# A change to a kernel

A Trainium2 kernel in raw Bass. Each change is traced through the code before it is run; then its result is given, and at the end why.

## The inputs

The reference program's inputs, by name, type and shape:

~~~text
x: float32 [4, 512, 512]
ctx_1024: float32 [4, 512, 256]
mask_BxS2_bf1: bool [4, 512]
L0_attn_Wq_w: float32 [512, 512]
L0_attn_Wq_b: float32 [512]
L0_attn_Wk_w: float32 [32, 512]
L0_attn_Wk_b: float32 [32]
L0_attn_Wv_w: float32 [32, 512]
L0_attn_Wv_b: float32 [32]
L0_xattn_Wq: float32 [128, 256]
L0_xattn_bq: float32 [128]
L0_xattn_Wk: float32 [128, 256]
L0_xattn_bk: float32 [128]
L0_ffn_gate_up_packed: int32 [2816, 64]
L0_ffn_gate_up_scales: float16 [4, 2816]
L0_ffn_down_packed: int32 [512, 176]
L0_ffn_down_scales: float16 [11, 512]
L1_attn_Wqkv_w: float32 [1536, 512]
L1_attn_Wqkv_b: float32 [1536]
L1_attn_out_w: float32 [512, 512]
L1_attn_out_b: float32 [512]
L1_xattn_Wq: float32 [512, 2048]
L1_xattn_Wk: float32 [256, 1024]
L1_xattn_Wv: float32 [256, 1024]
L1_xattn_Wo: float32 [2048, 512]
L1_ffn_Wr: float32 [32, 512]
L1_ffn_U: float32 [32, 512, 16]
L1_ffn_V: float32 [32, 16, 512]
L1_ffn_attr: float32 [32, 32]
L1_ffn_Wa: float32 [1, 32]
~~~

## The kernel

This version passes the check below. Parts that the changes do not touch are left out, as marked.

~~~python
from contextlib import ExitStack
import concourse.bass as bass
from concourse import mybir
P = 128
F32 = mybir.dt.float32
F32R = mybir.dt.float32r
BF16 = mybir.dt.bfloat16
F16 = mybir.dt.float16
I32 = mybir.dt.int32
U32 = mybir.dt.uint32
U8 = mybir.dt.uint8
ALU = mybir.AluOpType
ACT = mybir.ActivationFunctionType
AX = mybir.AxisListType
B, S, D = 4, 512, 512
QT = S // P
T = B * QT
KC = D // P
TOK = B * S
NH, HD = 16, 32
# ... lines 21 to 61 left out
def weight_prep(st, name, loads, jobs, fills=()):
    nc = st.nc
    loaded, filled, turned, hi_done, lo_done = st.sems("w_loaded", "w_filled", "w_turned", "w_hi", "w_lo")
    with ExitStack() as stack:
        sb, ps = tensors(nc, stack)
        bank = ps(f"{name}_banks", [P, 2, 512])
        with nc.Block() as block:
            @block.sync
            def _(sp):
                if fills:
                    sp.wait_ge(filled, len(fills))
                for dst, src in loads:
                    sp.dma_start(dst, src, allow_slow_non_contiguous=dst.shape[-1] <= 16).then_inc(loaded, 16)
# ... lines 75 to 79 left out
            def _(pe):
                pe.wait_ge(loaded, 16 * len(loads))
# ... lines 82 to 118 left out
def norm_stats(st, dve, std_ready, var_ready, chain, bn, mv):
# ... lines 120 to 128 left out
    link(dve.tensor_tensor(mv[:, 0, :], mean_e, mean_o, ALU.add))
    link(dve.tensor_tensor(mv[:, 5, :], mean_e, mean_o, ALU.subtract))
    link(dve.tensor_tensor(mv[:, 6, :], m2_e, m2_o, ALU.add))
    link(dve.tensor_tensor(mv[:, 5, :], mv[:, 5, :], mv[:, 5, :], ALU.mult))
    link(dve.tensor_scalar(mv[:, 6, :], mv[:, 6, :], 1.0 / D, 1e-5, ALU.mult, ALU.add))
    dve.scalar_tensor_tensor(mv[:, 1, :], mv[:, 5, :], 0.25, mv[:, 6, :], ALU.mult, ALU.add).then_inc(var_ready, 1)
# ... lines 135 to 137 left out
def norm_to_features(st, name, source=None):
# ... lines 139 to 141 left out
    with ExitStack() as stack:
# ... lines 143 to 147 left out
        with nc.Block() as block:
            @block.vector
            def _(dve):
# ... lines 151 to 153 left out
                def normalise(t, s):
                    dve.wait_ge(bank_free, t + 1)
                    if source is None:
                        dve.tensor_scalar(xn[s][:], st.x[:, t, :], mv[:, 3, bass.ds(t, 1)], mv[:, 4, bass.ds(t, 1)],
                                          ALU.mult, ALU.add).then_inc(xn_ready, 1)
                    else:
                        dve.tensor_copy(xn[s][:], source[:, t, :]).then_inc(xn_ready, 1)
                def take_lo(t, s):
                    dve.wait_ge(hi_done, t + 1)
                    dve.tensor_tensor(st.xT_lo[:, :, bass.ds(t * P, P)], bank[s][:],
                                      st.xT_hi[:, :, bass.ds(t * P, P)].bitcast(F32), ALU.subtract)\
                        .then_inc(bank_free, 1)
                normalise(0, 0)
                with dve.Fori(0, T // 2 - 1) as j:
                    for s in range(2):
                        normalise(2 * j + s + 1, 1 - s)
                        take_lo(2 * j + s, s)
                normalise(T - 1, 1)
                take_lo(T - 2, 0)
                take_lo(T - 1, 1)
            @block.scalar
            def _(act):
# ... lines 176 to 178 left out
                with act.Fori(0, T // 2) as j:
                    for s in range(2):
                        t = 2 * j + s
                        act.wait_ge(turned, t + 1)
                        act.activation(st.xT_hi[:, :, bass.ds(t * P, P)], bank[s][:], ACT.Copy).then_inc(hi_done, 1)
# ... lines 184 to 193 left out
def project(st, name, wT_hi, wT_lo, bias, kinds, q_dram, k_dram, v, vh):
# ... lines 195 to 200 left out
    rows = vh * HD
# ... lines 202 to 205 left out
    with ExitStack() as stack:
# ... lines 207 to 212 left out
        with nc.Block() as block:
            @block.tensor
            def _(pe):
                pe.sem_inc(v_turned, 2)
                with pe.Fori(0, B) as b:
# ... lines 218 to 223 left out
                    for f in range(NT):
# ... lines 225 to 231 left out
                        for c in range(KC):
                            for w, m in ((wT_hi, st.xT_hi), (wT_hi, st.xT_lo), (wT_lo, st.xT_hi)):
                                last = pe.matmul(bank[f % 2][:], w[:, c, f * P:(f + 1) * P],
                                                 m[:, c, bass.ds(b * S, S)], start=(n == 0), stop=(n == 3 * KC - 1))
# ... lines 236 to 256 left out
            def _(dve):
                dve.sem_inc(lo_done, NQK)
                dve.sem_inc(v_read, 1)
                with dve.Fori(0, B) as b:
                    for f in range(NT):
                        if f >= NQK:
                            n = f - NQK
                            dve.wait_ge(v_turned, b * NV + n + 3)
                            for q in range(QT):
                                last = dve.tensor_copy(v[:, b * QT + q, n * vh:(n + 1) * vh, 0:HD],
                                                       v_bank[:, q, 0:rows].rearrange("p (h d) -> p h d", h=vh))
                            last.then_inc(v_read, 1)
                        else:
                            dve.wait_ge(hi_done, b * NQK + f + 1)
                            dve.scalar_tensor_tensor(lo[f % 2][:], bank[f % 2][:], bias[:, f:f + 1],
                                                     hi[f % 2][:].bitcast(F32), ALU.add, ALU.subtract)\
                                .then_inc(lo_done, 1)
            @block.sync
            def _(sp):
                for s in range(2):
                    sp.sem_inc(stored[s], 32)
                with sp.Fori(0, B) as b:
                    for f in range(NQK):
                        dram, f0 = (q_dram, f) if kinds[f] == "q" else (k_dram, f - kinds.index("k"))
                        n = min(P, dram.shape[1])
                        sp.wait_ge(lo_done, b * NQK + f + 1 + NQK)
                        for part, tile in enumerate((hi, lo)):
                            sp.dma_start(dram[part, f0 * P:f0 * P + n, bass.ds(b * S, S)], tile[f % 2][0:n, :].bitcast(F32))\
                                .then_inc(stored[f % 2], 16)
                for s in range(2):
                    sp.wait_ge(stored[s], 32 * (B * in_slot[s] + 1))
def attend(st, name, q_dram, k_dram, v, per_head, out):
    nc = st.nc
    N = B * NH
    scale = HD ** -0.5
    STK = 3 * HD
    maxed, max_read, mrow_in, mrow_turned, mrow_ready, scored, exp_done, weighed, o_read = st.sems(
        "maxed", "max_read", "mrow_in", "mrow_turned", "mrow_ready", "scored", "exp_done", "weighed", "o_read")
    turned, oT_ready = st.sems("turned", "oT_ready")
    max_hi_done, rden_done, on_done, made, v_staged, v_hi_done, split_next, pT_hi_done, pT_lo_done, cleared = st.sems(
        "max_hi_done", "rden_done", "on_done", "made", "v_staged", "v_hi_done", "split_next", "pT_hi_done",
        "pT_lo_done", "cleared")
    R = 4
    loaded = st.sems(*(f"qk_loaded_{s}" for s in range(R)))
    add = out is st.x
    with ExitStack() as stack:
        sb, ps = tensors(nc, stack)
        qs = [sb(f"{name}_qs{s}", [P, S], F32R) for s in range(R)]
        ks = [sb(f"{name}_ks{s}", [P, S], F32R) for s in range(R)]
        pT = [sb(f"{name}_pT{s}", [P, QT, S], F32) for s in range(2)]
        pT_hi, pT_lo = ([w[:, s, :].rearrange("p (k q) -> p k q", k=QT) for s in range(2)]
                        for w in (st.xT_hi, st.xT_lo))
        mx = sb(f"{name}_mx", [P, QT, 1], F32)
        ms = sb(f"{name}_ms", [P, QT, P], F32R)
        rden = sb(f"{name}_rden", [P, QT, 1], F32)
        on = sb(f"{name}_on", [P, QT, HD], F32)
        vs = [sb(f"{name}_vs{s}", [P, QT, P], F32R) for s in range(2)]
        OUTS = 2 * HD + 1
        fold = sb(f"{name}_fold", [OUTS, HD + 1], F32)
        max_bank = ps(f"{name}_max_bank", [P, 2, S])
        score_bank = ps(f"{name}_score_bank", [P, QT, S])
        o_bank = ps(f"{name}_o_bank", [P, 512])
        m_bank = ps(f"{name}_m_bank", [P, QT, P])
        oT = sb(f"{name}_oT", [OUTS, S], F32)
        o4 = o_bank[:, 0:QT * (HD + 1)].rearrange("p (q d) -> p q d", q=QT)
        def rounds(eng, body):
            for s in range(R):
                body(s, s)
            with eng.Fori(1, N // R - 1) as j:
                for s in range(R):
                    body(R * j + s, s)
            for s in range(R):
                body(N - R + s, s)
        with nc.Block() as block:
            @block.sync
            def _(sp):
                def load(i, s):
                    b, h = i // NH, i % NH
                    cols, rows = bass.ds(b * S, S), bass.ds(h * HD, HD)
                    krows = rows if per_head else slice(0, HD)
                    sp.dma_start(qs[s][0:HD, :].bitcast(F32), q_dram[0, rows, cols]).then_inc(loaded[s], 16)
                    sp.dma_start(qs[s][HD:3 * HD, :].bitcast(F32), q_dram[:, rows, cols]).then_inc(loaded[s], 16)
                    sp.dma_start(ks[s][0:2 * HD, :].bitcast(F32), k_dram[:, krows, cols]).then_inc(loaded[s], 16)
                    sp.dma_start(ks[s][2 * HD:3 * HD, :].bitcast(F32), k_dram[0, krows, cols]).then_inc(loaded[s], 16)
                for s in range(R):
                    load(s, s)
                with sp.Fori(1, N // R) as j:
                    for s in range(R):
                        i = R * j + s
                        sp.wait_ge(scored, 2 * (i - R + 1))
                        load(i, s)
            @block.tensor
# ... lines 349 to 355 stand in the diff
                        last = pe.matmul(max_bank[:, q, :], qs[s][0:STK, c:c + P], ks[s][0:STK, :],
                                         start=True, stop=True)
                    last.then_inc(maxed, 1)
                def max_rows(i):
                    pe.wait_ge(mrow_in, i + 1)
                    pe.wait_ge(mrow_ready, i + 1)
                    for q in range(QT):
                        last = pe.matmul(m_bank[:, q, :], ms[:, q, :], st.ident_r[:], start=True, stop=True)
                    last.then_inc(mrow_turned, 1)
                def scores(i, s, half):
                    pe.wait_ge(mrow_ready, i + 2)
                    pe.wait_ge(exp_done, 2 * i + half + 1)
                    for kt in (2 * half, 2 * half + 1):
                        last = pe.matmul(score_bank[:, kt, :], ks[s][0:STK + 2, kt * P:(kt + 1) * P],
                                         qs[s][0:STK + 2, :], start=True, stop=True)
                    last.then_inc(scored, 1)
                def weigh(i, s, half):
                    if half == 0:
                        pe.wait_ge(v_staged, i + 1)
                        pe.wait_ge(o_read, i + 1)
                    pe.wait_ge(pT_lo_done, 2 * i + half + 5)
                    for kt in (2 * half, 2 * half + 1):
                        for m, part in enumerate((pT_hi, pT_lo)):
                            last = pe.matmul(o_bank[:], vs[s % 2][:, kt, :], part[s % 2][:, kt, :],
                                             start=(kt == 0 and m == 0), stop=(kt == QT - 1 and m == 1))
                    if half:
                        last.then_inc(weighed, 1)
                def turn(i):
                    pe.wait_ge(oT_ready, i + 1)
                    for q in range(QT):
                        last = pe.matmul(o4[:, q, :], oT[:, q * P:(q + 1) * P], fold[:],
                                         start=True, stop=True)
# ... lines 388 to 402 stand in the diff
                        turn(i - 1)
                pe.sem_inc(mrow_turned, 1)
                pe.sem_inc(weighed, 2)
                pe.wait_ge(made, 1)
# ... lines 407 to 412 stand in the diff
                turn(N - 1)
            @block.gpsimd
            def _(pool):
                pool.wait_ge(made, 1)
                with pool.Fori(0, N // 2) as j:
                    for s in range(2):
                        i = 2 * j + s
                        pool.wait_ge(weighed, i + 1)
                        values = v[:, bass.ds(i // NH * QT, QT), i % NH if per_head else 0, :]
                        pool.tensor_copy(vs[s][:, :, 0:HD], values).then_inc(v_hi_done, 1)
                        pool.wait_ge(v_hi_done, i + 1)
                        pool.sem_inc(split_next, 1)
                        pool.tensor_tensor(vs[s][:, :, HD:2 * HD], values, vs[s][:, :, 0:HD].bitcast(F32),
                                           ALU.subtract).then_inc(v_staged, 1)
            @block.scalar
            def _(act):
                act.sem_inc(exp_done, 2)
                act.sem_inc(mrow_ready, 1)
                def rows(i, s):
                    act.wait_ge(mrow_turned, i + 2)
                    act.activation(qs[s][STK:STK + 2, :], m_bank[STK:STK + 2, :, :].rearrange("p q c -> p (q c)"),
                                   ACT.Copy).then_inc(mrow_ready, 1)
                def take_oT(i):
                    act.wait_ge(weighed, i + 3)
                    act.activation(oT[:], o_bank[0:OUTS, :], ACT.Copy).then_inc(oT_ready, 1)
                def step(i, s):
                    def take_hi(half):
                        tiles = slice(2 * half, 2 * half + 2)
                        act.wait_ge(exp_done, 2 * i + half + 3)
                        act.wait_ge(weighed, i + 1)
                        act.activation(pT_hi[s % 2][:, tiles, :], pT[s % 2][:, tiles, :], ACT.Copy)\
                            .then_inc(pT_hi_done, 1)
                    for half in range(2):
                        tiles = slice(2 * half, 2 * half + 2)
                        act.wait_ge(scored, 2 * i + half + 1)
                        act.wait_ge(pT_lo_done, 2 * i + half + 1)
                        act.activation(pT[s % 2][:, tiles, :], score_bank[:, tiles, :], ACT.Exp, scale=scale)\
                            .then_inc(exp_done, 1)
                    take_hi(0)
                    if not isinstance(i, int) or i >= 1:
                        take_oT(i - 1)
                    if not isinstance(i, int) or i < N - 1:
                        rows(i + 1, (s + 1) % R)
                    take_hi(1)
                rows(0, 0)
                rounds(act, step)
                take_oT(N - 1)
# ... lines 460 to 465 stand in the diff
                def split_max(i):
                    dve.wait_ge(max_read, 2 * i + 3)
                    dve.wait_ge(mrow_turned, i + 1)
                    dve.tensor_scalar(ms[:, :, STK:STK + 1], mx[:], -1.0, None, ALU.mult).then_inc(max_hi_done, 1)
                    dve.wait_ge(max_hi_done, i + 1)
# ... lines 471 to 487 stand in the diff
                    dve.tensor_tensor(pT_lo[s % 2][:, tiles, :], pT[s % 2][:, tiles, :],
# ... lines 489 to 504 stand in the diff
                for s in range(R):
                    dve.memset(ks[s][STK:STK + 2, :].bitcast(F32), 1.0)
                dve.memset(ms[:].bitcast(F32), 0.0)
                dve.memset(fold[:], 0.0)
                for w in vs:
                    last = dve.memset(w[:].bitcast(F32), 0.0)
                last.then_inc(cleared, 1)
                dve.wait_ge(cleared, 1)
                for w in vs:
                    dve.memset(w[:, :, 2 * HD:OUTS].bitcast(F32), 1.0)
                dve.tensor_copy(fold[0:HD, 0:HD], st.ident[0:HD, 0:HD])
                dve.tensor_copy(fold[HD:2 * HD, 0:HD], st.ident[HD:2 * HD, HD:2 * HD])
                dve.tensor_copy(fold[2 * HD:OUTS, HD:HD + 1], st.ident[2 * HD:OUTS, 2 * HD:OUTS]).then_inc(made, 1)
                reduce(0, 0)
# ... lines 519 to 526 stand in the diff
    st.ident = sb("ident", [P, P], F32)
    st.ident_r = sb("ident_r", [P, P], F32R)
    st.xT_hi = sb("xT_hi", [P, KC, TOK], F32R)
    st.xT_lo = sb("xT_lo", [P, KC, TOK], F32R)
def column(v):
    return v.rearrange("(p a) -> p a", a=1)
def layer0_attention(st, Wq_w, Wq_b, Wk_w, Wk_b, Wv_w, Wv_b):
    nc = st.nc
    kinds = ["q"] * KC + ["k", "v"]
    q_dram = nc.dram_tensor("l0_q", (2, D, TOK), F32).ap()
    k_dram = nc.dram_tensor("l0_k", (2, HD, TOK), F32).ap()
    norm_to_features(st, "l0a")
    with ExitStack() as outer:
        sb, _ = tensors(nc, outer)
        v = sb("l0_v", [P, T, 1, HD], F32)
        with ExitStack() as stack:
            sb, _ = tensors(nc, stack)
            wT_hi = sb("l0_wT_hi", [P, KC, len(kinds) * P], F32R)
            wT_lo = sb("l0_wT_lo", [P, KC, len(kinds) * P], F32R)
            bias = sb("l0_bias", [P, len(kinds)], F32)
            with ExitStack() as loading:
                sb, _ = tensors(nc, loading)
                wq = sb("l0_wq", [P, KC, D], F32)
                wkv = sb("l0_wkv", [HD, 2, D], F32)
                loads = [(wq[:], Wq_w.rearrange("(f p) d -> p f d", p=P)),
                         (wkv[:, 0, :], Wk_w), (wkv[:, 1, :], Wv_w),
                         (bias[:, 0:KC], Wq_b.rearrange("(f p) -> p f", p=P)),
                         (bias[0:HD, KC:KC + 1], column(Wk_b)), (bias[0:HD, KC + 1:KC + 2], column(Wv_b))]
                jobs = [([wq[:, f, c * P:(c + 1) * P] for f in range(KC)],
                         wT_hi[:, c, 0:D], wT_lo[:, c, 0:D]) for c in range(KC)]
                jobs += [([wkv[:, n, c * P:(c + 1) * P]], wT_hi[:, c, D + n * P:D + n * P + HD],
                          wT_lo[:, c, D + n * P:D + n * P + HD]) for c in range(KC) for n in range(2)]
                fills = [w[:, :, D:].bitcast(F32) for w in (wT_hi, wT_lo)] + [bias[:, KC:]]
                weight_prep(st, "l0w", loads, jobs, fills)
            project(st, "l0p", wT_hi, wT_lo, bias, kinds, q_dram, k_dram, v, 1)
        attend(st, "l0s", q_dram, k_dram, v, False, st.x)
def load_context(st, ctx_in, ctxT_hi, ctxT_lo, more_loads, more_jobs, name, fills=()):
    with ExitStack() as stack:
        sb, _ = tensors(st.nc, stack)
        raw = sb(f"{name}_ctx", [P, T, C], F32)
        loads = [(raw[:], ctx_in.rearrange("b (q p) c -> p (b q) c", p=P))] + more_loads
        jobs = [([raw[:, b * QT + q, c * P:(c + 1) * P] for q in range(QT)],
                 ctxT_hi[:, c, b * S:(b + 1) * S], ctxT_lo[:, c, b * S:(b + 1) * S])
                for b in range(B) for c in range(CC)]
        weight_prep(st, name, loads, jobs + more_jobs, fills)
def feature_attention(st, ctx_in, Wq, bq, Wk, bk):
    nc = st.nc
    assert S == D
    norm_to_features(st, "l0x")
    with ExitStack() as stack:
        sb, ps = tensors(nc, stack)
        ctxT_hi = sb("fa_ctxT_hi", [P, CC, TOK], F32R)
        ctxT_lo = sb("fa_ctxT_lo", [P, CC, TOK], F32R)
        wT_hi = sb("fa_wT_hi", [P, CC, 2 * P], F32R)
        wT_lo = sb("fa_wT_lo", [P, CC, 2 * P], F32R)
        bias = sb("fa_bias", [P, 2], F32)
        with ExitStack() as loading:
            sb2, _ = tensors(nc, loading)
            raw = sb2("fa_w", [P, 2, C], F32)
            loads = [(raw[:, 0, :], Wq), (raw[:, 1, :], Wk), (bias[:, 0:1], column(bq)), (bias[:, 1:2], column(bk))]
            jobs = [([raw[:, n, c * P:(c + 1) * P] for n in range(2)], wT_hi[:, c, :], wT_lo[:, c, :])
                    for c in range(CC)]
            load_context(st, ctx_in, ctxT_hi, ctxT_lo, loads, jobs, "fa_prep")
        hi = [sb(f"fa_hi{n}", [P, S], F32R) for n in range(2)]
        lo = [sb(f"fa_lo{n}", [P, S], F32R) for n in range(2)]
        prob = sb("fa_prob", [P, QT, S], F32)
        nmax = sb("fa_nmax", [P, QT], F32)
        den = sb("fa_den", [P, QT], F32)
        rden = sb("fa_rden", [P, QT], F32)
        attT_hi = sb("fa_attT_hi", [P, QT, S], F32R)
        attT_lo = sb("fa_attT_lo", [P, QT, S], F32R)
        xb_hi = sb("fa_xb_hi", [P, KC, S], F32R)
        xb_lo = sb("fa_xb_lo", [P, KC, S], F32R)
        work = [ps(f"fa_work{n}", [P, 512]) for n in range(2)]
        energy = ps("fa_energy", [P, QT, S])
        turn = [ps(f"fa_turn{n}", [P, 512]) for n in range(2)]
        U = 2 + QT
        worked, work_read, hi_done, scored, nmax_ready, exp_done, rden_done, prob_ready, turned, att_hi, turn_read, \
            staged = st.sems("worked", "work_read", "hi_done", "scored", "nmax_ready", "exp_done", "rden_done",
                             "prob_ready", "turned", "att_hi", "turn_read", "staged")
        with nc.Block() as block:
            @block.gpsimd
            def _(pool):
                with pool.Fori(0, B) as b:
                    pool.wait_ge(worked, U * b + 1)
                    pool.tensor_copy(xb_hi[:], st.xT_hi[:, :, bass.ds(b * S, S)])
                    pool.tensor_copy(xb_lo[:], st.xT_lo[:, :, bass.ds(b * S, S)]).then_inc(staged, 1)
            @block.tensor
            def _(pe):
                pe.sem_inc(worked, 1)
                with pe.Fori(0, B) as b:
                    for n in range(2):
                        pe.wait_ge(work_read, U * b + n + 1)
                        m = 0
                        for c in range(CC):
                            for w, x in ((wT_hi, ctxT_hi), (wT_hi, ctxT_lo), (wT_lo, ctxT_hi)):
                                last = pe.matmul(work[n][:], w[:, c, n * P:(n + 1) * P], x[:, c, bass.ds(b * S, S)],
# ... lines 624 to 664 left out
            def _(dve):
                dve.sem_inc(work_read, 2)
                dve.sem_inc(turn_read, 2)
                with dve.Fori(0, B) as b:
                    for n in range(2):
                        dve.wait_ge(hi_done, 2 * b + n + 1)
                        dve.scalar_tensor_tensor(lo[n][:], work[n][:], bias[:, n:n + 1], hi[n][:].bitcast(F32),
                                                 ALU.add, ALU.subtract).then_inc(work_read, 1)
# ... lines 673 to 677 left out
                    dve.reciprocal(rden[:], den[:]).then_inc(rden_done, 1)
                    dve.wait_ge(rden_done, b + 1)
                    for q in range(QT):
                        last = dve.tensor_scalar(prob[:, q, :], prob[:, q, :], rden[:, q:q + 1], None, ALU.mult)
# ... lines 682 to 686 left out
                    for t in range(QT):
                        dve.wait_ge(worked, U * b + 2 + t + 2)
                        xt = st.x[:, bass.ds(b * QT + t, 1), :].rearrange("p a d -> p (a d)")
                        dve.tensor_tensor(xt, work[t % 2][:], xt, ALU.add).then_inc(work_read, 1)
def turn_scales(nc, st, scale, gate_up_scales, down_scales):
    NC = scale.shape[2]
# ... lines 693 to 726 left out
def packed_ffn(st, gate_up_packed, gate_up_scales, down_packed, down_scales):
    nc = st.nc
    I = gate_up_packed.shape[0] // 2
    NC = I // P
# ... lines 731 to 733 left out
    with ExitStack() as stack:
# ... lines 735 to 757 left out
        loaded, chain, csc_ready, f_ready, scaled, w_ready, turned, w_hi, turn_read = st.sems(
# ... lines 759 to 769 left out
        with nc.Block() as block:
            @block.sync
            def _(sp):
                for dst, src in ((packed[:], gate_up_packed.rearrange("(f p) w -> p f w", p=P)),
                                 (dpacked[:], down_packed.rearrange("(o p) w -> p o w", p=P))):
                    sp.dma_start(dst, src).then_inc(loaded, 16)
# ... lines 776 to 779 left out
            def _(pe):
# ... lines 781 to 809 left out
                def chunk(c, s):
                    known = isinstance(c, int)
# ... lines 812 to 832 left out
            def _(act):
# ... lines 834 to 854 left out
                def chunk(c, s):
                    more = not (isinstance(c, int) and c == NC - 1)
# ... lines 857 to 876 left out
            def _(dve):
                dve.wait_ge(loaded, 32)
# ... lines 879 to 881 left out
                def unpack(c, part):
                    dst, keep, at = ((mag, MAG, 22), (sgn, SIGN - (1 << 32), 28))[part]
                    for j in range(8):
                        shift = at - 4 * j
                        op = ALU.logical_shift_left if shift >= 0 else ALU.logical_shift_right
                        gu_words = packed[:].rearrange("p (n c) w -> p c n w", n=2)[:, bass.ds(c, 1), :, :]\
                            .rearrange("p a n w -> p (a n) w")
                        dn_words = dpacked[:, :, bass.ds(c * (P // 8), P // 8)]
# ... lines 890 to 895 left out
                def decode(c, part):
                    base = 4 * c
                    if part == 0:
                        dve.tensor_copy(csc[:].rearrange("p r (n k) -> p r n k", n=3),
                                        scale[:, :, bass.ds(c, 1), :, :].rearrange("p r a n k -> p r (a n) k"))\
# ... lines 901 to 906 left out
                        dve.scalar_tensor_tensor(w32[:], g, 0.25, g, ALU.min, ALU.add).then_inc(f_ready, 1)
# ... lines 908 to 915 left out
                def take_lo(c, s, n):
                    dve.wait_ge(w_hi, 3 * c + n + 1)
                    hi, lo = (dn_hi[s][:], dn_lo[s][:]) if n == 2 else \
                        (x[s][:, n, :, :].rearrange("p k f -> p (k f)") for x in (gu_hi, gu_lo))
                    dve.tensor_tensor(lo, turn[n % 2][:], hi.bitcast(F32), ALU.subtract).then_inc(turn_read, 1)
# ... lines 921 to 930 left out
                def add_y(c, b, t):
# ... lines 932 to 934 left out
                    dve.tensor_tensor(yt, y_bank[t % 2][:], yt, ALU.add).then_inc(y_read, 1)
                def chunk(c, s):
                    first, final = isinstance(c, int) and c == 0, isinstance(c, int) and c == NC - 1
                    for b in range(B):
                        cp, bp = (c, b - 1) if b else (c - 1, B - 1)
                        adds = not (first and b == 0)
# ... lines 941 to 948 left out
                        if final:
# ... lines 950 to 954 left out
                        else:
                            take_lo(c + 1, 1 - s, b - 1)
# ... lines 957 to 959 left out
                for n in range(3):
                    take_lo(0, 0, n)
# ... lines 962 to 971 left out
                dve.tensor_scalar(ss[:, 1, :], ss[:, 0, :], 1.0 / D, 1e-6, ALU.mult, ALU.add).then_inc(ms_ready, 1)
# ... lines 973 to 975 left out
                for t in range(T):
                    dve.scalar_tensor_tensor(st.x[:, t, :], y[:, t, :], ss[:, 3, t:t + 1], st.x[:, t, :], ALU.mult,
                                             ALU.add)
# ... lines 979 to 982 left out
def layer1_attention(st, Wqkv_w, Wqkv_b, out_w, out_b):
# ... lines 984 to 988 left out
    with ExitStack() as outer:
        sb, _ = tensors(nc, outer)
        v = sb("l1_v", [P, T, NH, HD], F32)
        with ExitStack() as stack:
# ... lines 993 to 1006 left out
            project(st, "l1p", wT_hi, wT_lo, bias, kinds, q_dram, k_dram, v, P // HD)
# ... lines 1008 to 1012 left out
def output_projection(st, ao, out_w, out_b):
    nc = st.nc
    with ExitStack() as stack:
# ... lines 1016 to 1021 left out
        weight_prep(st, "op_prep", [(raw[:], out_w.rearrange("(f p) d -> p f d", p=P)),
                                    (bias[:], out_b.rearrange("(a d) -> a d", a=1).to_broadcast([P, D]))], jobs)
# ... lines 1024 to 1030 left out
        with nc.Block() as block:
            @block.gpsimd
            def _(pool):
                with pool.Fori(0, T) as t:
                    xt = st.x[:, bass.ds(t, 1), :].rearrange("p a d -> p (a d)")
                    pool.tensor_tensor(xt, xt, bias[:], ALU.add).then_inc(biased, 1)
# ... lines 1037 to 1070 left out
            def _(dve):
                dve.sem_inc(lo_done, 2)
                dve.sem_inc(read, 2)
                def copy(t, s):
                    dve.wait_ge(lo_done, t + 1)
                    dve.tensor_copy(a32[s][:], ao[:, bass.ds(t, 1), :].rearrange("p a d -> p (a d)"))\
                        .then_inc(copied, 1)
                def take_lo(t, s):
                    dve.wait_ge(hi_done, t + 1)
                    dve.tensor_tensor(a_lo[s][:], turn[s][:], a_hi[s][:].bitcast(F32), ALU.subtract)\
                        .then_inc(lo_done, 1)
                def add(t, s):
                    dve.wait_ge(biased, t + 1)
                    dve.wait_ge(done, t + 3)
                    xt = st.x[:, bass.ds(t, 1), :].rearrange("p a d -> p (a d)")
                    dve.tensor_tensor(xt, bank[s][:], xt, ALU.add).then_inc(read, 1)
                copy(0, 0)
                copy(1, 1)
                take_lo(0, 0)
                with dve.Fori(0, T // 2 - 1) as j:
                    for s in range(2):
                        t = 2 * j + s
                        copy(t + 2, s)
                        take_lo(t + 1, 1 - s)
                        add(t, s)
                take_lo(T - 1, 1)
                add(T - 2, 0)
                add(T - 1, 1)
def routed_mixture(st, Wr, U, V, attr, Wa, out):
    nc = st.nc
    NS, R = Wr.shape[0], U.shape[2]
    F = NS * R
# ... lines 1103 to 1105 left out
    with ExitStack() as stack:
# ... lines 1107 to 1116 left out
        with ExitStack() as loading:
            sb2, _ = tensors(nc, loading)
            wr = sb2("mix_wr", [NS, D], F32)
            u = sb2("mix_u", [P, P, R], F32)
            loads = [(wr[:], Wr), (u[:], U.rearrange("s (c h) r -> (s c) h r", c=KC)),
                     (attr_b[:].rearrange("p s a -> p (s a)"),
                      attr.rearrange("s a -> (s a)").rearrange("(o a) -> o a", o=1).to_broadcast([P, NS * AD])),
                     (wa_b[:, 0, :], Wa.to_broadcast([P, AD])),
                     (v32[:], V.rearrange("s r d -> (s r) d").rearrange("(c p) d -> p c d", p=P))]
            jobs = [([wr[:, c * P:(c + 1) * P]], wr_hi[:, c, 0:NS], wr_lo[:, c, 0:NS]) for c in range(KC)]
            for r in range(0, R, 4):
                hi, lo = (w[:].rearrange("p c (s r) -> p r s c", r=R)[:, r:r + 4] for w in (u_hi, u_lo))
# ... lines 1129 to 1136 left out
        first = sb("mix_first", [P, T, NS], F32)
# ... lines 1138 to 1161 left out
        with nc.Block() as block:
            @block.gpsimd
            def _(pool):
# ... lines 1165 to 1168 left out
                pool.affine_select(out=spread[:], in_=spread[:], compare_op=ALU.is_ge, fill=0.0, base=0,
                                   pattern=[[1, F]], channel_multiplier=-R).then_inc(made, 1)
                pool.wait_ge(made, 3)
                pool.affine_select(out=spread[:], in_=spread[:], compare_op=ALU.is_ge, fill=0.0, base=R - 1,
                                   pattern=[[-1, F]], channel_multiplier=R).then_inc(made, 1)
# ... lines 1174 to 1176 left out
            def _(pe):
# ... lines 1178 to 1206 left out
                with pe.Fori(0, B) as b:
                    for c in range(FC):
# ... lines 1209 to 1211 left out
                        for k in range(KC):
                            for w, x in ((u_hi, st.xT_hi), (u_hi, st.xT_lo), (u_lo, st.xT_hi)):
                                last = pe.matmul(hu_bank[c % 2][:], w[:, k, c * P:(c + 1) * P],
                                                 x[:, k, bass.ds(b * S, S)], start=(m == 0), stop=(m == 3 * KC - 1))
# ... lines 1216 to 1218 left out
                        for m, part in enumerate((gT_hi, gT_lo)):
                            last = pe.matmul(g_bank[c % 2][:], spread_r[:, c * P:(c + 1) * P],
                                             part[:, bass.ds(b * S, S)], start=(m == 0), stop=(m == 1))
# ... lines 1222 to 1261 left out
            def _(dve):
# ... lines 1263 to 1269 left out
                link(dve.tensor_tensor(attr_b[:], attr_b[:], wa_b[:].to_broadcast([P, NS, AD]), ALU.mult))
                dve.tensor_reduce(aw[:, 0, :], attr_b[:], AX.X, ALU.add).then_inc(aw_in, 1)
# ... lines 1272 to 1287 left out
                dve.tensor_tensor(e[:], sc[:], top[:, :, 0:1].to_broadcast(full), ALU.subtract).then_inc(e_in, 1)
# ... lines 1289 to 1291 left out
                numbers = number[:].to_broadcast(full)
                link(dve.tensor_tensor(first[:], numbers, idx_f[:, :, 0:1].to_broadcast(full), ALU.is_equal))
                link(dve.tensor_tensor(g[:], numbers, idx_f[:, :, 1:2].to_broadcast(full), ALU.is_equal))
                link(dve.tensor_tensor(g[:], g[:], first[:], ALU.add))
                dve.wait_ge(aw_out, 1)
                link(dve.tensor_scalar(aw[:, 1, :], aw[:, 1, :], 1.0, None, ALU.add))
                link(dve.reciprocal(aw[:, 2, :], aw[:, 1, :]))
                dve.wait_ge(e_out, 1)
                link(dve.tensor_reduce(den[:, 0, :], e[:], AX.X, ALU.add))
# ... lines 1301 to 1303 left out
                link(dve.tensor_reduce(den[:, 0, :], g[:], AX.X, ALU.add))
                link(dve.tensor_scalar(den[:, 0, :], den[:, 0, :], 1e-8, None, ALU.add))
                link(dve.reciprocal(den[:, 1, :], den[:, 0, :]))
                link(dve.tensor_tensor(g[:], g[:], over(den, 1, full), ALU.mult))
                link(dve.tensor_tensor(e[:], g[:], aw[:, 2:3, :].to_broadcast(full), ALU.mult))
                link(dve.tensor_reduce(den[:, 2, :], e[:], AX.X, ALU.add))
                link(dve.tensor_scalar(den[:, 3, :], den[:, 2, :], 0.2, 0.9, ALU.mult, ALU.add))
# ... lines 1311 to 1316 left out
                with dve.Fori(0, B) as b:
# ... lines 1318 to 1325 left out
                    for q in range(QT):
                        dve.wait_ge(out_done, b * QT + q + 1)
                        xt = st.x[:, bass.ds(b * QT + q, 1), :].rearrange("p a d -> p (a d)")
                        dve.tensor_tensor(xt, out_bank[q % 2][:], xt, ALU.add).then_inc(x_ready, 1)
# ... lines 1330 to 1336 left out
def over(rows, n, shape):
    return rows[:, n, :].rearrange("p (t a) -> p t a", a=1).to_broadcast(shape)
def reached(eng, sem, count):
    if not (isinstance(count, int) and count <= 0):
        eng.wait_ge(sem, count)
def cross_attention(st, ctx_in, mask, Wq, Wk, Wv, Wo):
# ... lines 1343 to 1350 left out
    with ExitStack() as stack:
# ... lines 1352 to 1404 left out
        def is_last(u):
            return isinstance(u, int) and u == NU - 1
        def is_first(u):
            return isinstance(u, int) and u == 0
        with nc.Block() as block:
            @block.sync
            def _(sp):
                def load(g):
                    for i, n in enumerate(STAGING):
                        before = g * PIECES + (-1, -2, 0, 1, 2)[i]
                        reached(sp, split, 2 * before + 2 if not (is_first(g) and i < 2) else 0)
                        if i == 0:
                            view = raw[n][:].rearrange("p (n c f) -> p n c f", n=2, c=CC)
                            for m, w in enumerate((Wk, Wv)):
                                sp.dma_start(view[:, m, :, :], w[:, bass.ds(g * HX, HX)]
                                             .rearrange("(c p) f -> p c f", p=P)).then_inc(raw_in[n], 16)
                        elif i < 3:
                            rows = slice((i - 1) * D // 2, i * D // 2)
                            sp.dma_start(raw[n][:].rearrange("p (c f) -> p c f", c=KC // 2),
                                         Wq[rows, bass.ds(g * NR * HX, NR * HX)].rearrange("(c p) f -> p c f", p=P))\
                                .then_inc(raw_in[n], 16)
                        else:
                            sp.dma_start(raw[n][:], Wo[bass.ds((g * NR + i - 3) * HX, HX), :]).then_inc(raw_in[n], 16)
                sp.dma_start(mask8[:].rearrange("p b s -> p (b s)"),
                             mask.rearrange("b s -> (b s)").rearrange("(o a) -> o a", o=1).to_broadcast([P, B * S]))\
# ... lines 1430 to 1434 left out
            def _(pool):
# ... lines 1436 to 1438 left out
                def split_weights(g):
                    loaded = ((64 * g + 32, 0), (32 * g + 16, 1), (64 * g + 48, 0), (32 * g + 32, 1), (64 * g + 64, 0))
                    for i, (count, n) in enumerate(loaded):
                        pool.wait_ge(raw_in[n], count)
                        if i == 0:
                            parts = [w[:].rearrange("p n c f -> p (n c f)") for w in kv_w]
                            reached(pool, k_done, B * g)
                            reached(pool, vT_done, B * g)
                        elif i < 3:
                            parts = [w[:, (i - 1) * KC // 2:i * KC // 2, :].rearrange("p c f -> p (c f)")
                                     for w in q_w]
                            reached(pool, q_done, NR * B * g)
                        else:
                            parts = [w[:, i - 3, :] for w in o_w]
                            reached(pool, out_done, QT * (NR * B * g - NR + i - 2) if not is_first(g) else 0)
# ... lines 1454 to 1461 left out
            def _(pe):
                def ctx_projection(u, bank, n):
                    cols = bass.ds(u % B * S, S)
# ... lines 1465 to 1467 left out
                def project_k(u):
                    pe.wait_ge(split, u // B * (2 * PIECES) + 2)
                    reached(pe, q_lo_done, 2 * u - 1)
                    ctx_projection(u, bank_a, 0).then_inc(k_done, 1)
                def project_vT(u):
                    pe.wait_ge(split, u // B * (2 * PIECES) + 2)
                    reached(pe, v_lo_done, u)
# ... lines 1475 to 1480 left out
                def project_q(u, r, part):
                    cols = bass.ds(u % B * S, S)
# ... lines 1483 to 1491 left out
                    if r == 0:
                        pe.wait_ge(k_lo_done, u + 1)
                        reached(pe, q_lo_done, 2 * u)
# ... lines 1495 to 1498 left out
                def score(u, s, r, q):
# ... lines 1500 to 1502 left out
                    reached(pe, maxed, QT * n + q - 1)
# ... lines 1504 to 1506 left out
                def turn_probabilities(u, r, kt):
                    n = NR * u + r
                    pe.wait_ge(exp_done, QT * n + QT)
                    reached(pe, pT_lo_done, QT * n + kt - 1)
# ... lines 1511 to 1514 left out
                def weigh(u, s, r, kt):
                    n = NR * u + r
                    pe.wait_ge(pT_lo_done, QT * n + kt + 1)
                    if kt == 0:
                        reached(pe, o_lo_done, n)
# ... lines 1520 to 1528 left out
                def project_out(n, r, q):
                    pe.wait_ge(o_lo_done, n + 1)
                    pe.wait_ge(split, n // (NR * B) * (2 * PIECES) + 8 + 2 * r)
                    reached(pe, added, QT * n + q)
# ... lines 1533 to 1599 left out
            def _(act):
                def take_k(u, s):
                    act.wait_ge(k_done, u + 1)
                    reached(act, scored, NR * QT * (u - 1))
                    act.activation(k_hi[s][:], bank_a[:], ACT.Copy).then_inc(k_hi_done, 1)
                def take_vT(u):
                    act.wait_ge(vT_done, u + 1)
                    reached(act, v_done, u)
                    act.activation(vT[:], bank_b[:], ACT.Copy).then_inc(vT_copied, 1)
                def take_v(u, s):
                    act.wait_ge(v_done, u + 1)
                    reached(act, weighed, NR * (u - 1))
                    act.activation(v_hi[s][:], bank_b[:], ACT.Copy).then_inc(v_hi_done, 1)
                def take_q(u, r):
                    n = NR * u + r
                    act.wait_ge(q_done, n + 1)
                    reached(act, scored, QT * (n - 1))
                    act.activation(q_hi[r][:], bank_a[:], ACT.Copy).then_inc(q_hi_done, 1)
                def exponential(u, r, q):
                    n = NR * u + r
                    act.wait_ge(maxed, QT * n + q + 1)
                    reached(act, clamped, n - 1)
                    act.activation(prob[:, q, :], prob[:, q, :], ACT.Exp, bias=nmax[:, q:q + 1], scale=-1.0,
                                   accum_out=den[:, r, 0, q:q + 1]).then_inc(exp_done, 1)
                def unit(u, s):
                    for r in range(NR):
# ... lines 1626 to 1637 left out
                        for kt in range(QT):
                            act.wait_ge(turned, QT * n + kt + 1)
                            reached(act, weighed, n)
# ... lines 1641 to 1650 left out
                        reached(act, out_done, QT * n)
# ... lines 1652 to 1660 left out
            def _(dve):
                def take_lo(hi_done, count, lo, bank, hi, lo_done):
                    dve.wait_ge(hi_done, count)
                    dve.tensor_tensor(lo, bank, hi.bitcast(F32), ALU.subtract).then_inc(lo_done, 1)
                def take_k(u, s):
                    take_lo(k_hi_done, u + 1, k_lo[s][:], bank_a[:], k_hi[s][:], k_lo_done)
                def take_v(u, s):
                    take_lo(v_hi_done, u + 1, v_lo[s][:], bank_b[:], v_hi[s][:], v_lo_done)
                def take_q(u, r):
                    take_lo(q_hi_done, NR * u + r + 1, q_lo[r][:], bank_a[:], q_hi[r][:], q_lo_done)
                def maximum(u, r, q):
                    n = NR * u + r
                    dve.wait_ge(scored, QT * n + q + 1)
                    reached(dve, turned, QT * n)
                    dve.wait_ge(mask_ready, u + 1)
                    dve.sem_inc(maximum_next, 1)
                    dve.tensor_tensor_reduce(prob[:, q, :], s_bank[q % 2][:], mask_bias[:], -scale, -LOW * 1e-5,
                                             ALU.add, ALU.min, nmax[:, q:q + 1]).then_inc(maxed, 1)
                def bias_of(u):
                    reached(dve, maxed, NR * QT * u)
                    dve.tensor_scalar(mask_bias[:], mask8[:, bass.ds(u % B, 1), :].rearrange("p a s -> p (a s)"),
                                      -LOW, LOW, ALU.mult, ALU.add).then_inc(mask_ready, 1)
                def take_pT(u, r, kt):
                    slot = kt % (QT - 1)
                    take_lo(pT_hi_done, QT * (NR * u + r) + kt + 1, pT_lo[:, slot, :], t_bank[kt % 2][:],
                            pT_hi[:, slot, :], pT_lo_done)
                def add(n, r, q):
                    dve.wait_ge(out_done, QT * n + q + 1)
                    xt = st.x[:, bass.ds(n // NR % B * QT + q, 1), :].rearrange("p a d -> p (a d)")
                    dve.scalar_tensor_tensor(xt, out_bank[:], den[:, r, 2, q:q + 1], xt, ALU.mult, ALU.add)\
                        .then_inc(added, 1)
                def unit(u, s):
                    for r in range(NR):
                        n = NR * u + r
                        def add_last(q):
                            if not (is_first(u) and r == 0):
                                add(n - 1, 1 - r, q)
# ... lines 1698 to 1731 left out
                        take_lo(o_hi_done, n + 1, o_lo[:], o_bank[:], o_hi[:], o_lo_done)
# ... lines 1733 to 1741 left out
                for q in range(QT):
                    add(NR * NU - 1, 1, q)
# ... lines 1744 to 1779 left out
~~~

## The check

Each version is built for the chip and then run in the instruction-level simulator with its race detector on. The run must end, and the outputs must be finite and agree with the reference within bounds. A version can fail by a data race, a semaphore race, a deadlock, NaN or inf, wrong values, a read of memory that it has not written, or a refusal by the build. The simulator fills memory that was never written with NaN and refuses most reads of bytes that still belong to an earlier tile.

## Change 1, to the kernel above

~~~diff
--- before.py
+++ after.py
@@ -349,7 +349,7 @@
             def _(pe):
                 def maxes(i, s, half):
                     if half == 0:
-                        pe.wait_ge(loaded[s], (64 // R) * (i - s) + 64)
+                        pe.wait_ge(loaded[s], 64 // R * (i - s) + 64)
                     pe.wait_ge(max_read, 2 * i + half + 1)
                     for q in range(2):
                         c = (2 * half + q) * P
@@ -388,15 +388,15 @@
                     last.then_inc(turned, 1)
                 def step(i, s):
                     first, final = isinstance(i, int) and i == 0, isinstance(i, int) and i == N - 1
-                    for half in range(2):
-                        if not final:
-                            maxes(i + 1, (s + 1) % R, half)
-                        if half == 0:
-                            scores(i, s, 0)
-                            scores(i, s, 1)
+                    scores(i, s, 0)
+                    scores(i, s, 1)
+                    if not final:
+                        maxes(i + 1, (s + 1) % R, 1)
                     if not first:
                         weigh(i - 1, s - 1, 0)
                         weigh(i - 1, s - 1, 1)
+                    if not (isinstance(i, int) and i >= N - 2):
+                        maxes(i + 2, (s + 2) % R, 0)
                     if not final:
                         max_rows(i + 1)
                     if not first:
@@ -407,6 +407,7 @@
                 maxes(0, 0, 0)
                 maxes(0, 0, 1)
                 max_rows(0)
+                maxes(1, 1, 0)
                 rounds(pe, step)
                 weigh(N - 1, 1, 0)
                 weigh(N - 1, 1, 1)
@@ -460,6 +461,8 @@
             @block.vector
             def _(dve):
                 def reduce(i, half):
+                    if half == 0:
+                        reached(dve, mrow_in, i)
                     dve.wait_ge(maxed, 2 * i + half + 1)
                     dve.tensor_reduce(mx[:, 2 * half:2 * half + 2, 0], max_bank[:], AX.X, ALU.max)\
                         .then_inc(max_read, 1)
@@ -471,17 +474,19 @@
                     dve.scalar_tensor_tensor(ms[:, :, STK + 1:STK + 2], mx[:], -1.0,
                                              ms[:, :, STK:STK + 1].bitcast(F32), ALU.mult, ALU.subtract)\
                         .then_inc(mrow_in, 1)
-                def normalise(i):
-                    b, h = i // NH, i % NH
-                    dest = out[:, bass.ds(b * QT, QT), bass.ds(h * HD, HD)]
+                def invert(i):
                     dve.wait_ge(turned, i + 1)
                     dve.reciprocal(rden[:], o4[:, :, HD:HD + 1]).then_inc(rden_done, 1)
+                def dest(i):
+                    return out[:, bass.ds(i // NH * QT, QT), bass.ds(i % NH * HD, HD)]
+                def normalise(i):
                     dve.wait_ge(rden_done, i + 1)
-                    dve.tensor_tensor(on[:] if add else dest, o4[:, :, 0:HD], rden[:].to_broadcast([P, QT, HD]),
+                    dve.tensor_tensor(on[:] if add else dest(i), o4[:, :, 0:HD], rden[:].to_broadcast([P, QT, HD]),
                                       ALU.mult).then_inc(o_read, 1)
+                def add_out(i):
                     if add:
                         dve.wait_ge(o_read, i + 2)
-                        dve.tensor_tensor(dest, dest, on[:], ALU.add).then_inc(on_done, 1)
+                        dve.tensor_tensor(dest(i), dest(i), on[:], ALU.add).then_inc(on_done, 1)
                 def take_lo(i, s, half):
                     tiles = slice(2 * half, 2 * half + 2)
                     dve.wait_ge(pT_hi_done, 2 * i + half + 1)
@@ -489,16 +494,21 @@
                                       pT_hi[s % 2][:, tiles, :].bitcast(F32), ALU.subtract).then_inc(pT_lo_done, 1)
                 def step(i, s):
                     first, final = isinstance(i, int) and i == 0, isinstance(i, int) and i == N - 1
+                    earlier = not (isinstance(i, int) and i < 2)
+                    if earlier:
+                        invert(i - 2)
                     if not final:
                         reduce(i + 1, 0)
+                    if earlier:
+                        normalise(i - 2)
                     if not first:
                         take_lo(i - 1, s - 1, 1)
+                    if earlier:
+                        add_out(i - 2)
                     if not final:
                         reduce(i + 1, 1)
                         split_max(i + 1)
                     take_lo(i, s, 0)
-                    if not first:
-                        normalise(i - 1)
                 dve.sem_inc(pT_lo_done, 4)
                 dve.sem_inc(max_read, 1)
                 dve.sem_inc(o_read, 1)
@@ -519,8 +529,12 @@
                 reduce(0, 1)
                 split_max(0)
                 rounds(dve, step)
-                take_lo(N - 1, 1, 1)
-                normalise(N - 1)
+                for i in (N - 2, N - 1):
+                    invert(i)
+                    normalise(i)
+                    add_out(i)
+                    if i == N - 2:
+                        take_lo(N - 1, 1, 1)
 def persistent(st):
     sb, _ = tensors(st.nc, st.ctx)
     st.x = sb("x_res", [P, T, D], F32)
~~~

### Trace

1. Diff inventory, all inside `attend`.
- `maxes`: the `loaded` wait count loses its parentheses.
- PE `step`: both `scores` come first, then `maxes(i + 1, ., 1)`, `weigh(i - 1)`, `maxes(i + 2, ., 0)`, `max_rows(i + 1)` and `turn(i - 1)`. Touches max_bank, qs, ks and o_bank.
- PE prelude gains `maxes(1, 1, 0)`.
- DVE `reduce` gains `reached(dve, mrow_in, i)` for half 0 (mx).
- `normalise` is split into `invert`, `normalise`, `add_out` and a helper `dest(i)` (rden, on, o_bank, out).
- DVE `step` runs the output work for i-2, spread through the step.
- DVE tail finishes N-2 and N-1 around `take_lo(N - 1, 1, 1)`.

2. `64 // R * (i - s) + 64` parses left to right as (64 // 4) * (i - s) + 64, the same value. For unit 6 in slot 2 it is 16*4+64 = 128, two rounds of four DMAs at 16 each. For the new call with s=2, i=4j+2, the unit is 4j+4 in slot 0, so the count is 64(j+1)+64. Correct.

3. Can the earlier half-0 read see an unloaded slot, or hold back its load? `load(i + 2)` waits `scored` at 2(i-1), reached by `scores(i - 2)`. PE issues that two steps earlier. The next load of the slot waits for `scores(i + 2)`, which follows both halves of `maxes(i + 2)` in PE order, and matmuls complete in program order per the Trainium skill's TensorE page. Increments of the next round therefore cannot reach an earlier `loaded` wait.

4. Does each unit get both halves once? The prelude gives (0,0), (0,1), (1,0). Step 0 gives (1,1), (2,0); step 30 gives (31,1), (32,0). Step N-3=61 gives (62,1), (63,0); step 62 gives (63,1) and skips the second call; step 63 gives none. The sequence stays half 0, half 1 per unit, so the `maxed` counts still identify halves. The loop's i ends at 59, so the integer test catches 62 and 63 in the unrolled tail.

5. max_bank reuse: `maxes(i,half)` waits `max_read` at 2i+half+1. With DVE's initial 1, that means 2i+half reduces are finished. `maxes(2,2,0)` waits for 5, which is reduce(1,1). The two banks are never written while DVE reads them.

6. mx is the buffer put at risk. `maxes(i + 2, 0)` now precedes `max_rows(i + 1)`, so `maxed` no longer implies that `split_max(i + 1)` has read mx. Can `reduce(i + 2, 0)` overwrite it early? The new wait asks `mrow_in` for i+2. `split_max(i + 1)` ends with the STT that gives exactly i+2, and it precedes that reduce on DVE. `reduce(0,0)` has integer count 0 and is skipped; `reduce(1,0)` waits for 1 after `split_max(0)`. `reached` is a module function. The half-1 reduce follows in the same queue. The overwrite is closed, without self-deadlock.

7. ms and m_bank. `split_max(i)` waits `mrow_turned` at i+1, meaning the initial 1 plus max_rows(0..i-1). `max_rows(i)` waits `mrow_ready` at i+1, so rows(i-1) has read m_bank. `scores(i)` waits `mrow_ready` at i+2, so rows(i) has written partitions 96:98. Moving `scores` ahead leaves these waits in place.

8. o_bank. `turn(i - 1)` ends PE step i; DVE's `invert(i - 2)` starts DVE step i and waits `turned` at i-1, satisfied by `turn(i - 2)` at the end of PE step i-1. `weigh(i - 1, ., 0)` waits `o_read` at i: the initial 1 plus normalise(0..i-2). So PE cannot write while `invert` or `normalise` reads. ACT's `take_oT(i - 1)` waits for weigh(i-1), which follows that normalise. No two engines meet in the bank.

9. rden. `invert(i - 2)` overwrites what `normalise(i - 3)` read. The case with add false has no DVE wait on `o_read`. It still waits for turn(i-2), which follows weigh(i-2), which waited `o_read` at i-1, i.e. normalise(i-3) done. The read is ordered in both modes. `normalise(i)` waits `rden_done` at i+1 for the reciprocal.

10. on. `add_out(i)` waits `o_read` at i+2, exactly 1 plus i+1 normalises. Overwriting by `normalise(i - 2)` follows the wait for the reciprocal of i-2, issued after `add_out(i - 3)`. VectorE is strict FIFO, and the reciprocal also needs output from PE, so the older read is complete. `dest(i)` columns differ between neighbouring units, each written once.

11. Does the new order deadlock in step i? DVE: invert(i-2) has turn(i-2); reduce(i+1,0) has maxes(i+1,0) from PE step i-1; normalise(i-2) needs nothing later. `take_lo(i - 1, ., 1)` needs ACT's `take_hi(1)` of i-1, after rows(i), which needs max_rows(i) from PE step i-1. `reduce(i + 1, 1)` needs PE `maxes(i + 1, 1)`, after scores(i). These scores need rows(i) and the exponentials of i-1, all from ACT step i-1. No cycle so far.

12. PE in step i: `weigh(i - 1, ., 1)` needs `pT_lo_done` at 2(i-1)+6, i.e. take_lo(i-1,1); that precedes reduce(i+1,1) on DVE. `maxes(i + 2, 0)` needs `max_read` 2i+5, reduce(i+1,1), itself needing only the earlier `maxes(i + 1, 1)`. Then `max_rows(i + 1)` needs split_max(i+1), and `turn(i - 1)` needs `take_oT(i - 1)`. ACT reaches that after exp(i) and take_hi(i,0), which need this step's scores and older work. ACT's rows(i+1) needs max_rows(i+1), ahead of turn. DVE's final `take_lo(i, s, 0)` has ACT's take_hi(0). The step drains.

13. First trip: PE `maxes(1,1,0)` waits `max_read` 3, given by reduce(0,1). DVE step 0 does reduce(1,0), reduce(1,1), split_max(1), take_lo(0,0). Steps 0 and 1 skip the output; step 2 starts with unit 0. PE `weigh(0)` in step 1 needs `o_read` 1, the initial increment. `weigh(1)` in step 2 needs 2, normalise(0) in DVE step 2, before take_lo(1,1). Counts fit.

14. Tail: DVE step 63 finishes unit 61. `invert(62)` waits `turned` 63 from turn(62), the end of PE step 63; this turn needs weigh(62), with `o_read` 63 and take_lo(62,1), both in DVE step 63. PE weigh(63,0) then needs `o_read` 64, normalise(62); its half 1 needs take_lo(63,1), which DVE issues after add_out(62). ACT's take_hi(63,1) comes after take_oT(62) and waits only weigh(61). Then take_oT(63), turn(63), invert(63) complete. No wait is circular.

15. pT slots: exp(i,half) waits `pT_lo_done` 2i+half+1, initial 4, so take_lo(i-2,half) is done; the order of `take_lo` calls is unchanged. In the loops, i-2 is at least 2, so `// NH` and `% NH` see no negative value. No tensor, shape or engine changes, so legality and space stay put. How many registers the longer loops use cannot be read here.

16. Weighing: no fault found. The riskiest access is `reduce(i + 1, 0)` writing mx ahead of the old PE ordering, closed by `reached(dve, mrow_in, i)`. Second is the deferred output work against `weigh`, closed by `pe.wait_ge(o_read, i + 1)`. The forecast is that the version passes, with residual risk in the builder's registers.

Verdict before the run: it passes the check (chance of passing: 92 in 100).

### Result

The version passed the check.

## Why change 1 passed

A near version failed with a data race:

~~~text
RaceCondition: Single-core race (core 0)
WRITE(l0s_mx) without proper synchronization with prior op READ(l0s_mx) which is DVE instruction #126, but this WRITE is only synchronized with DVE instructions through #125.
Prior Instruction I-1821 : DVE TensorScalarPtr wait:S[max_hi_done_35]>=2 out=[dt.float32r@l0s_ms_set+97:[[512, 128], [128, 4]]] in=[dt.float32@l0s_mx_set:[[4, 128], [1, 4]], -1, dt.float32@l0s_ms_set+96:[[512, 128], [128, 4]]] op0=AluOpType.mult reverse0=False op1=AluOpType.subtract reverse1=False apply_transpose=False is_tensor_scalar_addr=False is_scalar_tensor_tensor=True is_tensor_tensor_scan=False negate_second_output=False  update:S[mrow_in_26]++1
[cut]
~~~

From that version to this one:

~~~diff
--- before.py
+++ after.py
@@ -462,4 +462,6 @@
             def _(dve):
                 def reduce(i, half):
+                    if half == 0:
+                        reached(dve, mrow_in, i)
                     dve.wait_ge(maxed, 2 * i + half + 1)
                     dve.tensor_reduce(mx[:, 2 * half:2 * half + 2, 0], max_bank[:], AX.X, ALU.max)\
~~~

The weak place is `mx`. `split_max(i + 1)` reads it last in the `scalar_tensor_tensor` that increments `mrow_in`, and `reduce(i + 2, 0)` overwrites it. In the earlier kernel PE issued `maxes` for a unit only after `max_rows` of the unit before, and `max_rows` waits `mrow_in`. The `maxed` wait on DVE therefore also covered that read. The change puts `maxes(i + 2, (s + 2) % R, 0)` ahead of `max_rows(i + 1)`, so `maxed` no longer carries it.

The near version lacks only `reached(dve, mrow_in, i)`. Its message names DVE instruction #126, which waits `max_hi_done` at 2 and updates `mrow_in`: the `scalar_tensor_tensor` of `split_max(1)`. The write is likely `reduce(2, 0)`, ordered only through #125. `reduce(1, 0)` was still covered, because the prelude runs `max_rows(0)` before `maxes(1, 1, 0)`.

With the added line `reduce(2, 0)` waits `mrow_in` at 2, which that read itself supplies. Half 1 follows the same wait. The deciding rule, that DVE program order alone does not order this write after the read, comes from the message. The Trainium skill's VectorE page gives a related warning: its DRAIN does not make a same-engine read-after-write safe. The hazard here is write-after-read, which that measurement does not cover.

The trace in hindsight. The forecast was right. Step 6 decided it: `mrow_in` reaches i+2 only with the last `mx` read of `split_max(i + 1)`, and the near version's message confirms that this wait is needed.

Step 14 is false in "waits only weigh(61)". `take_hi(1)` of unit 63 also waits `exp_done` at 2*63+1+3 = 130, that is the initial 2 plus 128 exponentials. Its `weighed` wait at 64 is the initial 2 plus 62, so weigh(61) is right, and the drain still holds.

The pass settles, for the build and simulator, the register doubt left open in step 15 and the absence of a deadlock argued in steps 11 to 14. No chip run is shown.

To carry over. When a producer's work is moved ahead of its own wait on another engine, list which older reads of the reused buffer that wait covered indirectly, and check that the overwriting instruction is now ordered after the last such read by a wait or an explicit drain, even on its own DVE queue.
